# A change to a kernel

A Trainium2 kernel in raw Bass. Each change is traced through the code before it is run; then its result is given, and at the end why.

## The inputs

From the reference program:

~~~python
kernel_name = 'mk_dlrm_tower_d1_rec_r8_261d0f'
~~~

The reference program's inputs, by name, type and shape:

~~~text
dense_ctx: float32 [512, 16]
ids: int32 [512, 40]
tbl_0: float32 [125000, 16]
tbl_1: float32 [1250, 16]
tbl_2: float32 [125000, 16]
tbl_3: float32 [1250, 16]
tbl_4: float32 [125000, 16]
tbl_5: float32 [1250, 16]
tbl_6: float32 [1000, 16]
tbl_7: float32 [125000, 16]
tbl_8: float32 [1250, 16]
tbl_9: float32 [1000, 16]
tbl_10: float32 [1000, 16]
tbl_11: float32 [1000, 16]
tbl_12: float32 [12500, 16]
tbl_13: float32 [1250, 16]
tbl_14: float32 [1000, 16]
tbl_15: float32 [1000, 16]
tbl_16: float32 [1250, 16]
tbl_17: float32 [1000, 16]
tbl_18: float32 [125000, 16]
tbl_19: float32 [1250, 16]
tbl_20: float32 [1250, 16]
tbl_21: float32 [125000, 16]
tbl_22: float32 [125000, 16]
tbl_23: float32 [125000, 16]
tbl_24: float32 [1000, 16]
tbl_25: float32 [1250, 16]
tbl_26: float32 [12500, 16]
tbl_27: float32 [125000, 16]
tbl_28: float32 [1250, 16]
tbl_29: float32 [1250, 16]
tbl_30: float32 [12500, 16]
tbl_31: float32 [125000, 16]
tbl_32: float32 [1000, 16]
tbl_33: float32 [1250, 16]
tbl_34: float32 [1000, 16]
tbl_35: float32 [1000, 16]
tbl_36: float32 [125000, 16]
tbl_37: float32 [125000, 16]
tbl_38: float32 [1250, 16]
tbl_39: float32 [125000, 16]
W_top1: float32 [400, 512]
b_top1: float32 [512]
W_top2: float32 [512, 256]
b_top2: float32 [256]
W_top3: float32 [256, 1]
L0_rec_k0: float32 [128, 40, 40]
L0_rec_k1: float32 [128, 128, 40]
L0_rec_k2: float32 [128, 128, 40]
~~~

## The kernel

This version passes the check below.

~~~python
from contextlib import ExitStack
import concourse.bass as bass
from concourse import mybir
F32 = mybir.dt.float32
F32R = mybir.dt.float32r
BF16 = mybir.dt.bfloat16
I32 = mybir.dt.int32
ALU = mybir.AluOpType
ACT = mybir.ActivationFunctionType
AX = mybir.AxisListType
B = 512
M = 40
D = 16
H = 128
DENSE = 16
N1, N2 = 512, 256
P = 128
TILES = B // P
CH = 512
CHUNKS = D * P // CH
GB = P // D
NG = CH // P
TG = NG * CHUNKS
DT = 8
PARTS = 3
XK = PARTS * M
SHIFTS = M // 2 + 1
S_IN = P // M
KP = S_IN * M
K1B = SHIFTS // S_IN
P1_RING = 4
R = 4
BLOCKS = M // R
SLOTS = NG * BLOCKS
TSLOTS = CHUNKS * SLOTS
SHARE_GATHERING, SHARE_REST = "YZYZYZYZYZ", "ZYZYZZYZYZ"
GATHERING = 8
GATHER_AT = [m * 5 // 2 for m in range(M)]
BLK_BANKS = 4
TMP_RING = 4
ACC = 2
AT_U1, AT_PICK = 1, 8
AT_V = [3 + 4 * i for i in range(K1B)]
MM_LAG = 4
AT_X1 = 36
AT_G = 5
AT_FINAL = 3
AT_TURN = (36, 39)
AT_SPLIT = 26
AT_L3 = 26
L3_STEP = 5
AT_L3_END = AT_L3 + M // L3_STEP
FIRST = 32
WARM = 30
LAG = 2 * GB
BASE = 64
def share(k):
    return (SHARE_GATHERING if k % TSLOTS < GATHERING * BLOCKS else SHARE_REST)[k % BLOCKS]
def count(kind, k):
    if k < 0:
        return count(kind, k + TSLOTS) - count(kind, TSLOTS - 1)
    return sum(share(x) == kind for x in range(k + 1))
def adds(k):
    if k < 0:
        return adds(k + TSLOTS) - adds(TSLOTS - 1)
    return sum(share(x) == "Z" and not first_of(x) for x in range(k + 1))
def first_of(k):
    return share(k) not in [share(x) for x in range(k // BLOCKS * BLOCKS, k)]
NY, NZ, NADD = count("Y", TSLOTS - 1), count("Z", TSLOTS - 1), adds(TSLOTS - 1)
def misc_items(q, last):
    items = [(AT_G + BLOCKS * n, "G", n) for n in range(NG)]
    if not (last and q == CHUNKS - 1):
        items += [(AT_U1, "U1", 0), (AT_PICK, "PICK", 0)]
    if q == CHUNKS - 2 and not last:
        items += [(at, "T", i) for i, at in enumerate(AT_TURN)]
    return sorted(items)
MISC0 = 2
NMISC = sum(len(misc_items(q, False)) for q in range(CHUNKS))
assert NADD % TMP_RING == 0 and TSLOTS % BLK_BANKS == 0 and CHUNKS * K1B % P1_RING == 0
def misc_of(q, what, i, last):
    before = sum(len(misc_items(x, last)) for x in range(q))
    return before + [x[1:] for x in misc_items(q, last)].index((what, i))
def build(nc, t_):
    ctx = ExitStack()
    with ctx:
        def sb(name, shape, dt=F32):
            return ctx.enter_context(nc.sbuf_tensor(name, shape, dt))
        ids_now = sb("ids_now", [P, M], I32)
        emb = sb("emb", [P, M * D])
        rest = sb("rest", [P, D, M])
        parts = sb("parts", [P, D, XK], BF16)
        x0s = sb("x0s", [XK, CHUNKS * CH], BF16)
        x0t = sb("x0t", [P, 2, NG, M])
        u1 = sb("u1", [KP, CH])
        p1 = sb("p1", [KP, P1_RING, CH])
        x1h = sb("x1h", [H, 2, CH], F32R)
        x1l = sb("x1l", [H, 2, CH], F32R)
        acc = sb("acc", [P, 2, ACC + R, H])
        tmp_z = sb("tmp_z", [P, TMP_RING, R, H])
        x2t = sb("x2t", [P, 2, H])
        diag = sb("diag", [P, 2, GB, M + 1])
        mask = sb("mask", [P, GB])
        gsb = sb("gsb", [H, M + 1, P + LAG])
        k1h = sb("k1h", [H, M, H], F32R)
        k1l = sb("k1l", [H, M, H], F32R)
        k1raw = sb("k1raw", [H, M, H])
        k2w = sb("k2w", [H, M, H])
        k0w = sb("k0w", [KP, K1B, H])
        k0_turned = sb("k0_turned", [KP, K1B * H])
        rot = sb("rot", [XK, (K1B + 1) * KP], BF16)
        pick = sb("pick", [XK, M], BF16)
        ident_b = sb("ident_b", [P, P], BF16)
        ROT_N = (K1B + 1) * KP
        consts = sb("consts", [P, ROT_N + M + P])
        z1 = sb("z1", [P, B])
        z2 = sb("z2", [P, LAG + B])
        z3 = sb("z3", [P, LAG + B])
        dense = sb("dense", [DENSE, B])
        w1 = sb("w1", [P, 3, N1])
        w1d = sb("w1d", [DENSE, N1])
        w2 = sb("w2", [P, N1 // P, N2])
        w3 = sb("w3", [P, N2 // P])
        b1 = sb("b1", [P, N1 // P])
        b2 = sb("b2", [P, N2 // P])
        h1 = sb("h1", [P, N1 // P, B])
        h2 = sb("h2", [P, N2 // P, B])
        y = sb("y", [1, B])
        ps = ctx.enter_context(nc.psum_tensor("ps", [P, 8, CH], F32))
        ACC1, VB, MISC = 4, 5, 7
        L3_BANK = VB + 1
        H1_BANKS, H2_BANKS, Y_BANK = (ACC1, VB, VB + 1, 0), (1, 2), 3
        def sem(name):
            return ctx.enter_context(nc.semaphore(name))
        s_ids = sem("s_ids")
        s_const = sem("s_const")
        s_k0 = sem("s_k0")
        s_k1 = sem("s_k1")
        s_mask = sem("s_mask")
        s_tail = sem("s_tail")
        s_first = sem("s_first")
        s_gather = sem("s_gather")
        s_out = sem("s_out")
        s_sel = sem("s_sel")
        s_k1h = sem("s_k1h")
        s_k1l = sem("s_k1l")
        s_k0w = sem("s_k0w")
        s_zero = sem("s_zero")
        s_turned = sem("s_turned")
        s_x0s = sem("s_x0s")
        s_h1_ps, s_h1, s_h2_ps, s_h2, s_y_ps, s_y = (sem(x) for x in ("s_h1_ps", "s_h1", "s_h2_ps", "s_h2", "s_y_ps", "s_y"))
        s_part0 = sem("s_part0")
        s_rest = sem("s_rest")
        s_part1 = sem("s_part1")
        s_parts = sem("s_parts")
        s_misc = sem("s_misc")
        s_took = sem("s_took")
        s_v = sem("s_v")
        s_p1 = sem("s_p1")
        s_mm1 = sem("s_mm1")
        s_x1h = sem("s_x1h")
        s_x1l = sem("s_x1l")
        s_z1 = sem("s_z1")
        s_blk = sem("s_blk")
        s_y4 = sem("s_y4")
        s_z4 = sem("s_z4")
        s_add = sem("s_add")
        s_x2t = sem("s_x2t")
        s_diag = sem("s_diag")
        s_l3 = sem("s_l3")
        s_z3 = sem("s_z3")
        s_z2 = sem("s_z2")
        passed = sem("passed")
        def wait_alone(eng, s, value):
            eng.wait_ge(s, value)
            eng.sem_inc(passed, 1)
        def misc_count(t, q, what, i, last):
            return t * NMISC + (BASE + MISC0 + misc_of(q, what, i, last) + 1)
        def gathered(t):
            return t * (M * 16) + (M - FIRST) * 16
        def split_range(part):
            return (slice(0, FIRST), slice(FIRST, M), slice(0, M))[part]
        def tile_loop(eng, body):
            with eng.Fori(0, TILES - 1) as t:
                body(t, False)
            body(TILES - 1, True)
        block = ctx.enter_context(nc.Block())
        @block.sync
        def _(sp):
            def load(out, name, s):
                sp.dma_start(out, t_[name]).then_inc(s, 16)
            sp.dma_start(ids_now[:, :], t_["ids"][0:P, :]).then_inc(s_ids, 16)
            load(consts[:, :], "consts", s_const)
            load(k0w[:, :, :], "k0_straight", s_k0)
            load(k0_turned[:, :], "k0_turned", s_k0)
            load(mask[:, :], "mask", s_mask)
            load(k1raw[:, :, :], "k1", s_k1)
            load(k2w[:, :, :], "k2", s_tail)
            sp.dma_start(w1[:, :, :], t_["W_top1"][0:3 * P, :].rearrange("(k p) n -> p k n", p=P)
                         ).then_inc(s_tail, 16)
            sp.dma_start(w1d[:, :], t_["W_top1"][3 * P:3 * P + DENSE, :]).then_inc(s_tail, 16)
            sp.dma_start(w2[:, :, :], t_["W_top2"].rearrange("(k p) n -> p k n", p=P)).then_inc(s_tail, 16)
            load(w3[:, :], "w3", s_tail)
            load(b1[:, :], "b1", s_tail)
            load(b2[:, :], "b2", s_tail)
            load(dense[:, :], "dense", s_tail)
            sp.wait_ge(s_first, FIRST * 16)
            with sp.Fori(1, TILES) as t:
                sp.wait_ge(s_gather, t * (M * 16) - FIRST * 16)
                sp.dma_start(ids_now[:, :], t_["ids"][bass.ds(t * P, P), :]).then_inc(s_ids, 16)
            sp.wait_ge(s_y, 1)
            sp.dma_start(t_["out"], y[:, :]).then_inc(s_out, 16)
            sp.wait_ge(s_out, 16)
        @block.gpsimd
        def _(pool):
            pool.sem_inc(s_add, BASE)
            def gather(m, s):
                nc.gpsimd.indirect_dma_start(
                    emb[:, m * D:(m + 1) * D], None, t_[f"tbl_{m}"],
                    bass.IndirectOffsetOnAxis(ap=ids_now[:, m:m + 1], axis=0)).then_inc(s, 16)
            def tile(t, last):
                for k in range(TSLOTS):
                    if share(k) == "Z" and not first_of(k):
                        n = k // BLOCKS
                        wait_alone(pool, s_z4, t * NZ + (BASE + count("Z", k)))
                        wait_alone(pool, s_add, t * NADD + (BASE + adds(k) - 1))
                        nc.gpsimd.tensor_tensor(acc[:, n % 2, ACC:, :], acc[:, n % 2, ACC:, :],
                                                tmp_z[:, (adds(k) - 1) % TMP_RING, :, :],
                                                ALU.add).then_inc(s_add, 1)
                    if not last and k in GATHER_AT:
                        if k == 0:
                            wait_alone(pool, s_ids, (t + 2) * 16)
                            wait_alone(pool, s_rest, t + (BASE + 1))
                        gather(GATHER_AT.index(k), s_gather)
            pool.wait_ge(s_ids, 16)
            for m in range(M):
                gather(m, s_first if m < FIRST else s_gather)
            tile_loop(pool, tile)
        @block.scalar
        def _(act):
            for s in (s_took, s_x1h, s_z4, s_z2, s_z3):
                act.sem_inc(s, BASE)
            for s in (s_part0, s_part1):
                act.sem_inc(s, BASE - 1)
            act.wait_ge(s_const, 16)
            nc.scalar.copy(rot[:, :], consts[0:XK, 0:ROT_N])
            nc.scalar.copy(pick[:, :], consts[0:XK, ROT_N:ROT_N + M])
            nc.scalar.copy(ident_b[:, :], consts[:, ROT_N + M:ROT_N + M + P]).then_inc(s_sel, 1)
            act.wait_ge(s_k1, 16)
            for i in range(5):
                m = slice(i * M // 5, (i + 1) * M // 5)
                nc.scalar.copy(k1h[:, m, :], k1raw[:, m, :]).then_inc(s_k1h, 1)
            emb_dm = emb[:, :].rearrange("p (m d) -> p d m", m=M)
            x0_db = x0s[:, :].rearrange("p (b d) -> p d b", d=D)
            def split0(t, part=2):
                act.wait_ge(s_gather, gathered(t)) if part else act.wait_ge(s_first, FIRST * 16)
                m = split_range(part)
                nc.scalar.copy(parts[:, :, m], emb_dm[:, :, m]).then_inc(s_part0, 1)
            def split1(t, part=2):
                act.wait_ge(s_rest, t + (BASE + min(part, 1)))
                m = split_range(part)
                nc.scalar.copy(parts[:, :, M + m.start:M + m.stop], rest[:, :, m]).then_inc(s_part1, 1)
            def took_turned(i, bank, b, s):
                nc.scalar.copy(x0_db[:, i * DT:(i + 1) * DT, b],
                               ps[0:XK, bank, :].bitcast(BF16)[:, 0:DT * P].rearrange("p (d b) -> p d b", d=DT)[:, :, b]
                               ).then_inc(s, 1)
            def took_u1(c, value):
                wait_alone(act, s_p1, c * K1B + BASE)
                act.wait_ge(s_misc, value)
                nc.scalar.copy(u1[:, :], ps[0:KP, MISC, :]).then_inc(s_took, 1)
            def took_pick(slot, diag_value, value):
                wait_alone(act, s_diag, diag_value)
                act.wait_ge(s_misc, value)
                nc.scalar.copy(x0t[:, slot, :, :],
                               ps[:, MISC, 0:NG * M].rearrange("p (n m) -> p n m", m=M)).then_inc(s_took, 1)
            def contracted(place):
                nc.scalar.copy(gsb[:, :, place * GB:(place + 1) * GB].rearrange("p m b -> p b m"),
                               ps[:, MISC, 0:GB * (M + 1)].rearrange("p (b m) -> p b m", b=GB)).then_inc(s_took, 1)
            def lead_x1(c, slot):
                wait_alone(act, s_blk, (c - 1) * SLOTS + BASE)
                act.wait_ge(s_mm1, (c + 1) * K1B + BASE)
                nc.scalar.copy(x1h[:, slot, :], ps[:, ACC1, :]).then_inc(s_x1h, 1)
            def tile(t, last):
                for k in range(TSLOTS):
                    q, s = divmod(k, SLOTS)
                    c = t * CHUNKS + q
                    g, n, b = k // BLOCKS, s // BLOCKS, k % BLOCKS
                    if share(k) == "Z":
                        wait_alone(act, s_blk, t * TSLOTS + (BASE + k + 1))
                        if first_of(k):
                            wait_alone(act, s_x2t, t * TG + (BASE + g))
                            out = acc[:, g % 2, ACC:, :]
                        else:
                            wait_alone(act, s_add, t * NADD + (BASE + adds(k) - TMP_RING))
                            out = tmp_z[:, (adds(k) - 1) % TMP_RING, :, :]
                        for r in range(R):
                            m = R * b + r
                            last_ = nc.scalar.activation(out[:, r, :], ps[:, k % BLK_BANKS, r * H:(r + 1) * H],
                                                         ACT.Copy, scale=x0t[:, q % 2, n, m:m + 1])
                        last_.then_inc(s_z4, 1)
                    if q == CHUNKS - 2 and not last:
                        if s == AT_SPLIT:
                            split0(t + 1)
                        if s == AT_SPLIT + 4:
                            split1(t + 1)
                    if q == CHUNKS - 1 and s == AT_L3_END and not last:
                        act.wait_ge(s_l3, t + (BASE + 1))
                        nc.scalar.copy(z3[:, bass.ds(t * P, P)], ps[:, L3_BANK, 0:P]).then_inc(s_z3, 1)
                        nc.scalar.copy(z2[:, bass.ds(t * P, P)], gsb[:, M, 0:P]).then_inc(s_z2, 1)
                    if s == AT_X1 and not (last and q == CHUNKS - 1):
                        lead_x1(c + 1, (q + 1) % 2)
                    for at, what, i in misc_items(q, last):
                        if at != s:
                            continue
                        value = misc_count(t, q, what, i, last)
                        if what == "U1":
                            took_u1(c + 1, value)
                        if what == "PICK":
                            took_pick((q + 1) % 2, c * NG + BASE, value)
                        if what == "T":
                            act.wait_ge(s_misc, value)
                            took_turned(i, MISC, slice(0, P), s_took)
                        if what == "G":
                            wait_alone(act, s_z2, t + (BASE + (g == TG - 1 and not last)))
                            wait_alone(act, s_misc, value)
                            place = g + 1 if last else (g + 1) % TG
                            contracted(place)
            split0(0, 0)
            split1(0, 0)
            split0(0, 1)
            split1(0, 1)
            for i in range(D // DT):
                act.wait_ge(s_turned, i + 1)
                took_turned(i, i, slice(0, CH // D), s_x0s)
            took_u1(0, BASE + 1)
            took_pick(0, BASE, BASE + 2)
            for i in range(D // DT):
                took_turned(i, i, slice(CH // D, P), s_x0s)
            lead_x1(0, 0)
            tile_loop(act, tile)
            end = misc_count(TILES - 1, CHUNKS - 1, "G", NG - 1, True)
            act.wait_ge(s_misc, end + 1)
            contracted(TG + 1)
            act.wait_ge(s_took, end + 1)
            nc.scalar.copy(z2[:, (TILES - 1) * P:], gsb[:, M, :]).then_inc(s_z2, 1)
            act.wait_ge(s_misc, end + 2)
            nc.scalar.copy(z3[:, (TILES - 1) * P:], ps[:, MISC, 0:P + LAG]).then_inc(s_z3, 1)
            act.wait_ge(s_tail, 8 * 16)
            for i in range(N1 // P):
                act.wait_ge(s_h1_ps, i + 1)
                nc.scalar.activation(h1[:, i, :], ps[:, H1_BANKS[i], :], ACT.Relu, bias=b1[:, i:i + 1]).then_inc(s_h1, 1)
            for i in range(N2 // P):
                act.wait_ge(s_h2_ps, i + 1)
                nc.scalar.activation(h2[:, i, :], ps[:, H2_BANKS[i], :], ACT.Relu, bias=b2[:, i:i + 1]).then_inc(s_h2, 1)
            act.wait_ge(s_y_ps, 1)
            nc.scalar.copy(y[:, :], ps[0:1, Y_BANK, :]).then_inc(s_y, 1)
        @block.vector
        def _(dve):
            for s in (s_p1, s_x1l, s_z1, s_y4, s_x2t, s_diag):
                dve.sem_inc(s, BASE)
            for s in (s_rest, s_parts):
                dve.sem_inc(s, BASE - 1)
            for buf in (acc[:, 1, :, :], diag[:, 1, :, 0:M], gsb[:, :, 0:GB]):
                nc.vector.memset(buf, 0.0).then_inc(s_zero, 1)
            dve.wait_ge(s_mask, 16)
            for i in range(2):
                nc.vector.tensor_copy(diag[:, i, :, M], mask[:, :]).then_inc(s_zero, 1)
            dve.wait_ge(s_zero, 5)
            dve.wait_ge(s_k0, 32)
            k0_flat = k0w[:, :, :].rearrange("p k o -> p (k o)")
            nc.vector.tensor_tensor(k0_flat, k0_flat, k0_turned[:, :], ALU.add).then_inc(s_k0w, 1)
            for i in range(5):
                m = slice(i * M // 5, (i + 1) * M // 5)
                dve.wait_ge(s_k1h, i + 1)
                nc.vector.tensor_tensor(k1l[:, m, :], k1raw[:, m, :], k1h[:, m, :].bitcast(F32),
                                        ALU.subtract).then_inc(s_k1l, 1)
            emb_dm = emb[:, :].rearrange("p (m d) -> p d m", m=M)
            def split_rest(t, part=2):
                dve.wait_ge(s_part0, t + (BASE + min(part, 1)))
                m = split_range(part)
                nc.vector.tensor_tensor(rest[:, :, m], emb_dm[:, :, m], parts[:, :, m], ALU.subtract).then_inc(s_rest, 1)
            def split2(t, part=2):
                dve.wait_ge(s_part1, t + (BASE + min(part, 1)))
                m = split_range(part)
                nc.vector.tensor_tensor(parts[:, :, 2 * M + m.start:2 * M + m.stop], rest[:, :, m],
                                        parts[:, :, M + m.start:M + m.stop], ALU.subtract).then_inc(s_parts, 1)
            def pairs(c, q, i, u1_value):
                at = K1B * q + i
                wait_alone(dve, s_v, c * K1B + (BASE + i + 1))
                wait_alone(dve, s_mm1, c * K1B + (BASE + i + 1 - P1_RING))
                if i == 0:
                    wait_alone(dve, s_took, u1_value)
                nc.vector.tensor_tensor(p1[:, at % P1_RING, :], u1[:, :], ps[0:KP, VB + at % 2, :],
                                        ALU.mult).then_inc(s_p1, 1)
            def rest_x1(c, slot, cols):
                wait_alone(dve, s_x1h, c + (BASE + 1))
                nc.vector.tensor_tensor(x1l[:, slot, :], ps[:, ACC1, :], x1h[:, slot, :].bitcast(F32),
                                        ALU.subtract).then_inc(s_x1l, 1)
                nc.vector.tensor_reduce(z1[:, cols], ps[:, ACC1, :].rearrange("p (b d) -> p b d", d=D),
                                        AX.X, ALU.add).then_inc(s_z1, 1)
            def final(t, g, contracted):
                slot = (g - 1) % 2
                k = g * BLOCKS - 1
                wait_alone(dve, s_y4, t * (R * NY) + (BASE + R * count("Y", k)))
                wait_alone(dve, s_add, t * NADD + (BASE + adds(k)))
                wait_alone(dve, s_misc, contracted)
                nc.vector.tensor_reduce(x2t[:, slot, :], acc[:, slot, :, :].rearrange("p r h -> p h r"),
                                        AX.X, ALU.add).then_inc(s_x2t, 1)
            def tile(t, last):
                for k in range(TSLOTS):
                    q, s = divmod(k, SLOTS)
                    c = t * CHUNKS + q
                    g, n, b = k // BLOCKS, s // BLOCKS, k % BLOCKS
                    def contracted(x):
                        if x >= 0:
                            return misc_count(t, (x + 1) // NG, "G", (x + 1) % NG, last)
                        return misc_count(t - 1, (x + 1 + TG) // NG, "G", (x + 1 + TG) % NG, False)
                    if share(k) == "Y":
                        wait_alone(dve, s_blk, t * TSLOTS + (BASE + k + 1))
                        done = BASE + R * (count("Y", k) - 1)
                        if first_of(k):
                            wait_alone(dve, s_x2t, t * TG + (BASE + g))
                        for r in range(R):
                            m = R * b + r
                            out = acc[:, g % 2, r % ACC, :]
                            src = ps[:, k % BLK_BANKS, r * H:(r + 1) * H]
                            factor = x0t[:, q % 2, n, m:m + 1]
                            if first_of(k) and r < ACC:
                                nc.vector.tensor_scalar(out, src, factor, None, ALU.mult).then_inc(s_y4, 1)
                            else:
                                wait_alone(dve, s_y4, t * (R * NY) + (done + r - ACC + 1))
                                nc.vector.scalar_tensor_tensor(out=out, in0=src, scalar=factor, in1=out,
                                                               op0=ALU.mult, op1=ALU.add).then_inc(s_y4, 1)
                    if b == AT_FINAL:
                        final(t, g, contracted(g - 3))
                    if b == AT_G:
                        wait_alone(dve, s_misc, contracted(g - 2))
                        wait_alone(dve, s_blk, t * TSLOTS + (BASE + q * SLOTS + 1))
                        nc.vector.tensor_tensor(diag[:, g % 2, :, 0:M],
                                                x0t[:, q % 2, n, :].unsqueeze(1).to_broadcast([P, GB, M]),
                                                mask[:, :].unsqueeze(2).to_broadcast([P, GB, M]),
                                                ALU.mult).then_inc(s_diag, 1)
                    if not (last and q == CHUNKS - 1):
                        for i in range(K1B):
                            if s == AT_V[i] + 1:
                                pairs(c + 1, (q + 1) % CHUNKS, i, misc_count(t, q, "U1", 0, last))
                        if s == AT_X1 + 1:
                            rest_x1(c + 1, (q + 1) % 2, bass.ds((c + 1) * (CH // D), CH // D) if not last
                                    else slice((c + 1) * (CH // D), (c + 2) * (CH // D)))
                    if q == CHUNKS - 2 and not last:
                        if s == AT_SPLIT + 2:
                            split_rest(t + 1)
                        if s == AT_SPLIT + 6:
                            split2(t + 1)
            for part in range(2):
                split_rest(0, part)
                split2(0, part)
            for i in range(K1B):
                pairs(0, 0, i, BASE + 1)
            rest_x1(0, 0, slice(0, CH // D))
            tile_loop(dve, tile)
            final(TILES - 1, TG, misc_count(TILES - 1, (TG - 2) // NG, "G", (TG - 2) % NG, True))
        @block.tensor
        def _(pe):
            for s in (s_misc, s_v, s_mm1, s_blk, s_l3):
                pe.sem_inc(s, BASE)
            def bank_free(value):
                pe.wait_ge(s_took, value - 1)
            def turn(i, bank, s):
                out = ps[0:XK, bank, :].bitcast(BF16)
                for d in range(DT):
                    last = nc.tensor.transpose(out[:, d * P:(d + 1) * P], parts[:, i * DT + d, :], ident_b[:, :])
                last.then_inc(s, 1)
            def three_copies(q, value):
                bank_free(value)
                nc.tensor.matmul(ps[0:KP, MISC, :], rot[:, K1B * KP:(K1B + 1) * KP], x0s[:, q * CH:(q + 1) * CH],
                                 start=True, stop=True).then_inc(s_misc, 1)
            def turn_back(q, value):
                bank_free(value)
                for n in range(NG):
                    col = q * CH + n * P
                    last = nc.tensor.matmul(ps[:, MISC, n * M:(n + 1) * M], x0s[:, col:col + P], pick[:, :],
                                            start=True, stop=True)
                last.then_inc(s_misc, 1)
            def rotated(c, q, i):
                pe.wait_ge(s_p1, c * K1B + (BASE + i - 1))
                nc.tensor.matmul(ps[0:KP, VB + (K1B * q + i) % 2, :], rot[:, i * KP:(i + 1) * KP],
                                 x0s[:, q * CH:(q + 1) * CH], start=True, stop=True).then_inc(s_v, 1)
            def layer1(c, q, i):
                if i == 0:
                    pe.wait_ge(s_z1, c + BASE)
                pe.wait_ge(s_p1, c * K1B + (BASE + i + 1))
                nc.tensor.matmul(ps[:, ACC1, :], k0w[:, i, :], p1[:, (K1B * q + i) % P1_RING, :],
                                 start=(i == 0), stop=(i == K1B - 1)).then_inc(s_mm1, 1)
            def contract(g, x2t_value, diag_value, value):
                pe.wait_ge(s_x2t, x2t_value)
                pe.wait_ge(s_diag, diag_value)
                bank_free(value)
                nc.tensor.matmul(ps[:, MISC, 0:GB * (M + 1)], x2t[:, (g - 1) % 2, :],
                                 diag[:, (g - 1) % 2, :, :].rearrange("p b m -> p (b m)"),
                                 start=True, stop=True).then_inc(s_misc, 1)
            def layer3(bank, n, fields):
                for m in fields:
                    mm = nc.tensor.matmul(ps[:, bank, 0:n], k2w[:, m, :], gsb[:, m, 0:n],
                                          start=(m == 0), stop=(m == M - 1))
                return mm
            def tile(t, last):
                for k in range(TSLOTS):
                    q, s = divmod(k, SLOTS)
                    c = t * CHUNKS + q
                    g, n, b = k // BLOCKS, s // BLOCKS, k % BLOCKS
                    if s == 0:
                        pe.wait_ge(s_x1l, c + (BASE + 1))
                    old = k - BLK_BANKS
                    if share(old) == "Y":
                        pe.wait_ge(s_y4, t * (R * NY) + (BASE + R * count("Y", old)))
                    else:
                        pe.wait_ge(s_z4, t * NZ + (BASE + count("Z", old)))
                    cols = slice(n * P, (n + 1) * P)
                    for i, (x_, w_) in enumerate(((x1h, k1h), (x1h, k1l), (x1l, k1h))):
                        mm = nc.tensor.matmul(ps[:, k % BLK_BANKS, :], x_[:, q % 2, cols],
                                              w_[:, R * b:R * (b + 1), :].rearrange("p m o -> p (m o)"),
                                              start=(i == 0), stop=(i == 2))
                    mm.then_inc(s_blk, 1)
                    if not (last and q == CHUNKS - 1):
                        nq = (q + 1) % CHUNKS
                        for i in range(K1B):
                            if s == AT_V[i]:
                                if q == 0 and i == 0:
                                    pe.wait_ge(s_z3, t + BASE)
                                rotated(c + 1, nq, i)
                            if s == AT_V[i] + MM_LAG:
                                layer1(c + 1, nq, i)
                    if q == CHUNKS - 1 and AT_L3 <= s < AT_L3_END and not last:
                        if s == AT_L3:
                            pe.wait_ge(s_p1, (c + 1) * K1B + (BASE + K1B - 1))
                            pe.wait_ge(s_took, misc_count(t, q, "G", (AT_L3 - 1) // BLOCKS, last))
                        mm = layer3(L3_BANK, P, range((s - AT_L3) * L3_STEP, (s - AT_L3 + 1) * L3_STEP))
                        if s == AT_L3_END - 1:
                            mm.then_inc(s_l3, 1)
                    for at, what, i in misc_items(q, last):
                        if at != s:
                            continue
                        value = misc_count(t, q, what, i, last)
                        if what == "U1":
                            three_copies((q + 1) % CHUNKS, value)
                        if what == "PICK":
                            turn_back((q + 1) % CHUNKS, value)
                        if what == "T":
                            pe.wait_ge(s_parts, t + (BASE + 2))
                            bank_free(value)
                            turn(i, MISC, s_misc)
                        if what == "G":
                            contract(g, t * TG + (BASE + g + 1), t * TG + (BASE + g), value)
            pe.wait_ge(s_sel, 1)
            pe.wait_ge(s_part0, BASE)
            for i in range(WARM):
                nc.tensor.matmul(ps[0:KP, L3_BANK, :], rot[:, 0:KP], rot[:, 0:CH], start=True, stop=True)
            pe.wait_ge(s_parts, BASE + 1)
            for i in range(D // DT):
                turn(i, i, s_turned)
            pe.wait_ge(s_x0s, D // DT)
            three_copies(0, BASE + 1)
            rotated(0, 0, 0)
            turn_back(0, BASE + 2)
            rotated(0, 0, 1)
            pe.wait_ge(s_k0w, 1)
            for i in range(K1B):
                layer1(0, 0, i)
                if i + 2 < K1B:
                    rotated(0, 0, i + 2)
            pe.wait_ge(s_x0s, 2 * (D // DT))
            pe.wait_ge(s_k1l, 5)
            pe.wait_ge(s_zero, 5)
            pe.wait_ge(s_tail, 8 * 16)
            pe.wait_ge(s_took, BASE + MISC0)
            tile_loop(pe, tile)
            end = misc_count(TILES - 1, CHUNKS - 1, "G", NG - 1, True)
            pe.wait_ge(s_z1, BASE + TILES * CHUNKS)
            pe.wait_ge(s_z3, BASE + TILES - 1)
            def top1(i, k, start=False, stop=False):
                w, z = ((w1[:, 0, :], z1[:, :]), (w1[:, 1, :], z2[:, LAG:]), (w1[:, 2, :], z3[:, LAG:]),
                        (w1d[:, :], dense[:, :]))[k]
                return nc.tensor.matmul(ps[:, H1_BANKS[i], :], w[:, i * P:(i + 1) * P], z, start=start, stop=stop)
            for i in range(2):
                top1(i, 0, start=True)
                top1(i, 3)
            contract(TG, BASE + TILES * TG + 1, BASE + TILES * TG, end + 1)
            top1(2, 0, start=True)
            top1(2, 3)
            pe.wait_ge(s_took, end + 1)
            layer3(MISC, P + LAG, range(M)).then_inc(s_misc, 1)
            pe.wait_ge(s_y4, BASE + TILES * R * NY)
            pe.wait_ge(s_z4, BASE + TILES * NZ)
            top1(3, 0, start=True)
            top1(3, 3)
            pe.wait_ge(s_z2, BASE + TILES)
            for i in range(N1 // P):
                top1(i, 1)
            pe.wait_ge(s_z3, BASE + TILES)
            for i in range(N1 // P):
                top1(i, 2, stop=True).then_inc(s_h1_ps, 1)
            for i in range(N2 // P):
                for k in range(N1 // P):
                    pe.wait_ge(s_h1, k + 1)
                    mm = nc.tensor.matmul(ps[:, H2_BANKS[i], :], w2[:, k, i * P:(i + 1) * P], h1[:, k, :],
                                          start=(k == 0), stop=(k == N1 // P - 1))
                mm.then_inc(s_h2_ps, 1)
            for k in range(N2 // P):
                pe.wait_ge(s_h2, k + 1)
                mm = nc.tensor.matmul(ps[0:1, Y_BANK, :], w3[:, k:k + 1], h2[:, k, :],
                                      start=(k == 0), stop=(k == N2 // P - 1))
            mm.then_inc(s_y_ps, 1)
def lay_out(inputs):
    import numpy as np
    a = {f"tbl_{m}": inputs[f"tbl_{m}"] for m in range(M)}
    a["ids"] = inputs["ids"]
    a["dense"] = inputs["dense_ctx"].T
    k0 = inputs["L0_rec_k0"].transpose(1, 2, 0)
    straight = np.zeros((KP, K1B, H), k0.dtype)
    turned = np.zeros((KP, K1B, H), k0.dtype)
    fields = np.arange(M)
    for s in range(SHIFTS):
        k, i = divmod(s, S_IN)
        other = (fields + s) % M
        straight[i * M:(i + 1) * M, k] = k0[fields, other]
        if 0 < s < M // 2:
            turned[i * M:(i + 1) * M, k] = k0[other, fields]
    a["k0_straight"] = straight
    a["k0_turned"] = turned.reshape(KP, K1B * H)
    a["k1"] = inputs["L0_rec_k1"].transpose(1, 2, 0)
    a["k2"] = inputs["L0_rec_k2"].transpose(1, 2, 0)
    a["W_top1"] = inputs["W_top1"]
    a["W_top2"] = inputs["W_top2"]
    a["w3"] = inputs["W_top3"].reshape(N2 // P, P).T
    a["b1"] = inputs["b_top1"].reshape(N1 // P, P).T
    a["b2"] = inputs["b_top2"].reshape(N2 // P, P).T
    m_of = np.arange(XK) % M
    rows = np.arange(KP)
    shift = [(rows % M + k * S_IN + rows // M) % M for k in range(K1B)] + [rows % M]
    consts = np.zeros((P, (K1B + 1) * KP + M + P), np.float32)
    consts[0:XK, 0:(K1B + 1) * KP] = m_of[:, None] == np.concatenate(shift)[None, :]
    consts[0:XK, (K1B + 1) * KP:(K1B + 1) * KP + M] = m_of[:, None] == fields[None, :]
    consts[:, (K1B + 1) * KP + M:] = np.eye(P)
    a["consts"] = consts
    a["mask"] = (np.arange(P)[:, None] // D == np.arange(GB)[None, :]).astype(np.float32)
    return {k: np.ascontiguousarray(v) for k, v in a.items()}
def kernel(**inputs):
    import numpy as np
    import concourse.bacc as bacc
    from concourse.bass_utils import run_bass_kernel_spmd
    nc = bacc.Bacc("TRN2", target_bir_lowering=False, num_devices=1)
    laid = lay_out({k: np.asarray(v) for k, v in inputs.items()})
    tensors = {k: nc.dram_tensor(f"in_{k}", v.shape, mybir.dt.from_np(v.dtype), kind="ExternalInput").ap()
               for k, v in laid.items()}
    out = nc.dram_tensor("out_y", (B, 1), F32, kind="ExternalOutput").ap()
    tensors["out"] = out.rearrange("b o -> o b")
    build(nc, tensors)
    r = run_bass_kernel_spmd(nc, [{f"in_{k}": v for k, v in laid.items()}], core_ids=[0])
    return r.results[0]["out_y"]
~~~

## The check

Each version is built for the chip and then run in the instruction-level simulator with its race detector on. The run must end, and the outputs must be finite and agree with the reference within bounds. A version can fail by a data race, a semaphore race, a deadlock, NaN or inf, wrong values, a read of memory that it has not written, or a refusal by the build. The simulator fills memory that was never written with NaN and refuses most reads of bytes that still belong to an earlier tile. The race detector takes semaphore waits and drains, with what follows from them, as order. Queue order serves between TensorE's matmuls and transposes, except in the row-tile case below; on another engine it does not order a compute instruction's write after an earlier compute instruction's read, whatever the distance. It also counts as data races, when nothing orders them, two engines on one PSUM bank and 32-partition quadrant, reads included; two matmuls from different row tiles of one tiling mode into one bank and quadrant; and two Pool instructions in which different Q7 cores both read or both write the same 16 partitions, the cores being counted from each operand's start partition. A wait on an engine's compute instruction covers its earlier compute instructions. Most reads of SBUF or PSUM bytes last written under another tensor's name are refused, padding included.

## Change 1, to the kernel above

~~~diff
--- before.py
+++ after.py
@@ -39,15 +39,15 @@
 BLK_BANKS = 4
 TMP_RING = 4
 ACC = 2
-AT_U1, AT_PICK = 1, 8
-AT_V = [3 + 4 * i for i in range(K1B)]
-MM_LAG = 4
-AT_X1 = 36
-AT_G = 5
-AT_FINAL = 3
-AT_TURN = (36, 39)
-AT_SPLIT = 26
-AT_L3 = 26
+AT_U1, AT_PICK = 1, 11
+AT_V = [2 + 4 * i for i in range(K1B)]
+MM_LAG = 6
+AT_X1 = 35
+AT_G = 7
+AT_FINAL, AT_DIAG = 3, 5
+AT_TURN = (33, 35)
+AT_SPLIT = 22
+AT_L3 = 27
 L3_STEP = 5
 AT_L3_END = AT_L3 + M // L3_STEP
 FIRST = 32
@@ -432,7 +432,7 @@
                                                                op0=ALU.mult, op1=ALU.add).then_inc(s_y4, 1)
                     if b == AT_FINAL:
                         final(t, g, contracted(g - 3))
-                    if b == AT_G:
+                    if b == AT_DIAG:
                         wait_alone(dve, s_misc, contracted(g - 2))
                         wait_alone(dve, s_blk, t * TSLOTS + (BASE + q * SLOTS + 1))
                         nc.vector.tensor_tensor(diag[:, g % 2, :, 0:M],
~~~

### Trace

1. The diff, in order.
 - `AT_PICK` 8→11: slot of `turn_back`/`took_pick` (bank MISC=7, x0t, s_misc, s_took).
 - `AT_V` 3,7..27→2,6,..,26: rotated matmuls (banks 5/6, s_v) and `pairs` (p1, s_p1).
 - `MM_LAG` 4→6: `layer1` now at 8,12,..,32 (bank 4, s_mm1).
 - `AT_X1` 36→35: x1h, x1l, z1.
 - `AT_G` 5→7: contract and its copy at 7, 17, 27, 37 (MISC bank, gsb).
 - `AT_DIAG`=5 is a new name; the diag write stays at b=5.
 - `AT_TURN` (36,39)→(33,35): turns into MISC, writes of x0s.
 - `AT_SPLIT` 26→22: parts, rest.
 - `AT_L3` 26→27, so `AT_L3_END` 34→35: layer3 into bank 6, s_l3, z3, z2.
 - Second hunk: the diag branch tests `AT_DIAG` in place of `AT_G`.

2. Sizes: CHUNKS=4, NG=4, GB=8, TG=16, BLOCKS=10, SLOTS=40, TSLOTS=160, S_IN=3, KP=120, K1B=7, XK=120. No buffer changes shape.

3. The p1 and V rings. Does the longer lag overrun p1's four slots? `pairs` i waits `s_mm1` for layer1 i-3 by count, `BASE + i + 1 - P1_RING`, so i-3 completions, meaning layer1 0..i-4 done. For i=6 at slot 27, layer1 2 was issued at slot 16. PE does not wait behind it: layer1 i at AT_V[i]+6 needs pairs i at AT_V[i]+1. Rotated i waits for pairs i-2 before reusing its bank. The waits keep both rings ordered.

4. The diag and x2t rings. Diag at group g overwrites diag[g%2], last read by contract(g-1), and waits `contracted(g - 2)`, which names G index g-1, issued at b=7 of group g-1. Contract(g) at b=7 needs s_diag BASE+g, which diag(g-1) supplies, and s_x2t BASE+g+1, which `final` at b=3 supplies. `final` waits G index g-2, the last reader of x2t[(g-1)%2]. Moving G later than diag leaves these counts right.

5. PICK at 11. Could it overwrite x0t[(q+1)%2] while chunk q-1 readers remain? `took_pick` waits `s_misc`; before that matmul PE had waited, in slot 11, for the block of slot 7 of chunk q to be consumed, which covers DVE's or ACT's earlier readers, since each of these engines consumes in slot order, and the other is covered by its own earlier shares. `s_diag` covers the older diags. The first reader in the next chunk follows PE's `s_took` waits for G1 at 17 through s_blk. Ordered.

6. Splits and turns, q=2. The last gather is at k=39*5//2=97; split0 at s=22 is k=102, and it also waits `gathered(t+1)`. split2 is at s=28, before the turn at 33, which waits `s_parts` t+BASE+2. The last x0s reader in q=2 is rotated i=6 at s=26, ahead of the turn on PE; ACT writes x0s after the turn's s_misc. In q=3, `three_copies` at s=1 waits `bank_free`, covering both turned copies. These close.

7. The layer3 bank. In q=3 nq=0, so rotated i uses bank 5+i%2: i=5 (slot 22) uses bank 6, i=6 (slot 26) bank 5. The s_p1 wait at AT_L3 counts pairs 0..5 of the next chunk, so bank 6 has been read. The next user, rotated(c+1,1,0) at s=2, waits `s_z3`. The bank is safe.

8. The second wait at AT_L3: `pe.wait_ge(s_took, misc_count(t, q, "G", (AT_L3 - 1) // BLOCKS, last))`. (27-1)//10=2, so it names G n=2, whose slot is AT_G+20=27. Is that contract already issued? Within `tile`, the L3 block for a slot stands before `for at, what, i in misc_items(q, last)`. At s=27 the contract for n=2 therefore comes after this wait on the same PE queue. With the old constants the same expression, 25//10=2, named slot 25, one before 26.

9. Numbers for t=0, q=3. misc items: q=0 six, q=1 six, q=2 eight (two turns), total 20. Then q=3 sorted: U1 (1) index 20, G0 (7) 21, PICK (11) 22, G1 (17) 23, G2 (27) 24, G3 (37) 25. The wait is for 64+2+24+1=91. s_took starts at BASE=64, gains 2 from `took_u1(0)` and `took_pick(0)`, and one per item: after G1, index 23, it stands at 66+24=90.

10. Can anything else lift s_took to 91? The increments are in `took_u1`, `took_pick`, the T copy and `contracted`. The prologue turned copies go to s_x0s. ACT's next is `contracted` for G2, behind `wait_alone(act, s_misc, value)` with value 91; s_misc also stands at 90 until PE issues G2's matmul. PE cannot issue it, because it is held at the L3 wait. The cycle is PE L3 wait → ACT copy → s_misc 91 → PE contract, later in PE order.

11. Does the guard `not last` avoid it? Only for tile 3. The Fori body covers t=0..2 and reaches q=3, s=27 in its first trip. Everything up to there uses waits that earlier slots meet, so the stall is reached.

12. Remaining: lead_x1 at 35 waits s_mm1 for all seven layer1, last at 32; rest_x1 at 36 waits s_x1h; the z3 copy at 35 follows s_l3 from slot 34. Nothing there breaks earlier.

13. No earlier race, bad read or illegal operand was found. The stall of step 9 is certain on every schedule, since it is a same-queue order with a count short by one (90 against 91). The forecast is a hang in the first tile, fourth chunk, slot 27.

Verdict before the run: it deadlocks (chance of passing: 2 in 100).

### Result

The version deadlocked.

~~~text
DeadlockException: Deadlock detected!
simulate(): machine quiescent with 25 timeline(s) still parked — deadlock:
  Core 0: PE waits for ACT, ACT waits for PE.
  The program has branches, so an instruction said to be still to come may never run.
  Core 0: PE is stuck at I-8668 (Matmult, kernel.py:503): s_took (Sem127) is 90 and must be >= 91. ACT I-1443 (TensorCopy, kernel.py:269) adds 1 on each pass of its loop, and ACT is stuck in that loop at I-2631; 48 more instructions would add to it.
  Core 0: ACT is stuck at I-2631 (EventSemaphore, just before kernel.py:276): s_misc (Sem126) is 90 and must be >= 91. PE I-7395 (Matmult, kernel.py:475) adds 1 on each pass of its loop, and PE is stuck in that loop at I-8668; 49 more instructions would add to it.
  Core 0: SP is stuck at I-9723 (FusedRegOps, just before kernel.py:209): s_gather (Sem107) is 768 and must be >= 1408. PL I-230 (DMACopy, kernel.py:217) adds 16 on each pass of its loop, and PL is stuck in that loop at I-949; 39 more instruction
~~~

## Trying a fix

Step 8 finds it: `AT_L3 = 27` puts the wait before contract G2 in PE's slot 27. Steps 9 and 10 give the message's `s_took` 90 against 91, with ACT held by `s_misc` at 90. `layer3` reads G2's columns, so the wait must keep n=2 and layer 3 must start later.

~~~diff
--- before.py
+++ after.py
@@ -48,5 +48,5 @@
 AT_TURN = (33, 35)
 AT_SPLIT = 22
-AT_L3 = 27
+AT_L3 = 28
 L3_STEP = 5
 AT_L3_END = AT_L3 + M // L3_STEP
~~~

At slot 28, 27//10 is still 2, and G2's contract already stands at slot 27, so `s_took` can reach 91. Layer 3 then covers slots 28 to 35 and `AT_L3_END` is 36, still ahead of G3's copy at 37, which waits `s_z2`. The bank 6 waits keep their counts. The remaining risk is a fault later in the moved slots that the early stall hid; none was found in the turn, pick or ring waits. Chance of passing: 91 in 100.

The patched version passed the check.

The patched version passes, so 91 is reached and the moved slots meet no objection; it was not run on a chip. The patch cures the fault. It gives up slot 27 as layer 3's start and puts the `z2` and `z3` copies at slot 36, one before G3's copy. "layer 3 must start later" is too strong: the layer3 block placed after the `misc_items` loop would also issue G2 before the wait.

## Why change 1 failed

The rule comes from the code and the message: a wait must not stand ahead, on its own queue, of the matmul whose result it awaits. The Trainium skill's TensorE page keeps matmuls in program order, and its hang guide lists unsatisfiable semaphore waits as a cause, so a chip would hang too (not run). The original kernel was protected by `AT_G = 5`: G2 at slot 25, before `AT_L3 = 26`.

The trace in hindsight. The forecast of a hang was right. Step 8 decided it, step 9 gave the counts and step 10 closed the cycle through ACT. The result confirms that the first trip reaches this slot, as step 11 held. It does not test the closings in steps 3 to 7 beyond that point; the patched version, which keeps the change's other constants, met no objection from the simulator there.

To carry over. When slot constants of a hand-scheduled loop move, recompute each wait that names another item through those constants. Where the waiting engine itself issues that item, check that the issue comes earlier on its queue, including the order of blocks within one slot. Where another engine issues it, check that this engine can reach the issue without waiting for anything behind the wait.
